# A change to a kernel

A Trainium2 kernel in raw Bass. Each change is traced through the code before it is run; then its result is given, and at the end why.

## The inputs

From the reference program:

~~~python
kernel_name = 'mk_adj_preln_d1_adj_r2_b2a7dd'
_drawn_inputs = setup_inputs
def setup_inputs(seed: int=0):
    np.random.seed(seed)
    _w = jnp.asarray
    def _rec_inputs():
        import jax
        import jax.numpy as jnp
        _gk = jax.random.key(seed)
        x = 7.22e-05 + 1 * jax.random.normal(jax.random.fold_in(_gk, 1), (4096, 512), jnp.float32)
        _a = jax.random.bernoulli(jax.random.fold_in(_gk, 2), 0.00195312, (4096, 4096))
        _a = jnp.logical_or(_a, jnp.swapaxes(_a, -1, -2))
        _a = jnp.logical_or(_a, jnp.eye(4096, dtype=bool))
        _af = _a.astype(jnp.float32)
        adj = _af
        return (x, adj)
    x, adj = _rec_inputs()
    def _L0_gnn_setup():
        import jax, jax.numpy as jnp
        import numpy as np
        N = 4096
        D = 512
        key = jax.random.key(seed)
        ks = jax.random.split(key, 13)
        w_scale = 1.0 / np.sqrt(D)
        inp = {'query': jax.random.normal(ks[0], (N, D), dtype=jnp.float32), 'key': jax.random.normal(ks[1], (N, D), dtype=jnp.float32), 'value': jax.random.normal(ks[2], (N, D), dtype=jnp.float32), 'adj_matrix': jax.random.randint(ks[3], (N, N), 0, 2).astype(jnp.float32), 'Wq': jax.random.normal(ks[4], (D, D), dtype=jnp.float32) * w_scale, 'bq': jax.random.normal(ks[5], (D,), dtype=jnp.float32) * 0.01, 'Wk': jax.random.normal(ks[6], (D, D), dtype=jnp.float32) * w_scale, 'bk': jax.random.normal(ks[7], (D,), dtype=jnp.float32) * 0.01, 'Wv': jax.random.normal(ks[8], (D, D), dtype=jnp.float32) * w_scale, 'bv': jax.random.normal(ks[9], (D,), dtype=jnp.float32) * 0.01, 'Wm': jax.random.normal(ks[10], (D, D), dtype=jnp.float32) * w_scale, 'bm': jax.random.normal(ks[11], (D,), dtype=jnp.float32) * 0.01}
        return inp
    _L0_gnn_all = _L0_gnn_setup()
    _L0_gnn_in = {k: v for k, v in _L0_gnn_all.items() if k in ('key', 'value', 'Wq', 'bq', 'Wk', 'bk', 'Wv', 'bv', 'Wm', 'bm')}
    del _L0_gnn_all
    return {'x': x, 'adj': adj, 'L0_gnn_key': _L0_gnn_in['key'], 'L0_gnn_value': _L0_gnn_in['value'], 'L0_gnn_Wq': _L0_gnn_in['Wq'], 'L0_gnn_bq': _L0_gnn_in['bq'], 'L0_gnn_Wk': _L0_gnn_in['Wk'], 'L0_gnn_bk': _L0_gnn_in['bk'], 'L0_gnn_Wv': _L0_gnn_in['Wv'], 'L0_gnn_bv': _L0_gnn_in['bv'], 'L0_gnn_Wm': _L0_gnn_in['Wm'], 'L0_gnn_bm': _L0_gnn_in['bm']}
def setup_inputs(seed=0):
    import zlib
    import numpy as np
    out = dict(_drawn_inputs(seed))
    spreads = {}
    factors = {'L0_gnn_bq': 64.0, 'L0_gnn_bk': 64.0, 'L0_gnn_bv': 6.089, 'L0_gnn_bm': 5.69}
    for name, (base, spread) in spreads.items():
        noise = np.random.default_rng([zlib.crc32(name.encode()), seed]).standard_normal(out[name].shape)
        drawn = base * np.exp(spread * noise) if base else spread * noise
        out[name] = jnp.asarray(drawn.astype(out[name].dtype))
    for name, factor in factors.items():
        out[name] = (out[name] * factor).astype(out[name].dtype)
    return out
~~~

## The kernel

This version passes the check below. Parts that the changes do not touch are left out, as marked.

~~~python
import concourse.bass as bass
from concourse import mybir
from contextlib import ExitStack
def adjacency_attention(nc, x, adj, key, value, Wq, bq, Wk, bk, Wv, bv, Wm, bm, out):
    fp32 = mybir.dt.float32
    fp16 = mybir.dt.float16
    bf16 = mybir.dt.bfloat16
    i32 = mybir.dt.int32
    ALU = mybir.AluOpType
    ACT = mybir.ActivationFunctionType
    X = mybir.AxisListType.X
    ABSMAX = bass.bass_isa.ReduceOp.absmax
# ... lines 13 to 16 left out
    CW = 512
    CM = CW // P
    NC = M // CW
    NB = N // P
    STEPS = NB * NC
    PASS = 2 * NC
    NPASS = STEPS // PASS
    LAG_P = 9
    LAG_V = 11
    NPAIR = NC // 2
# ... lines 27 to 31 left out
    PSCALE = 16384.0
# ... lines 33 to 35 left out
    with ctx:
        def sb(name, shape, dt=fp32):
# ... lines 38 to 50 left out
        qT = sb("qT", [P, 2, 2, ND, P], fp16)
        pT = sb("pT", [P, 2, 2, CM, P], fp16)
        ph = sb("ph", [P, 2, CW], fp16)
        row = sb("row", [P, 2, D], fp16)
        drop = sb("drop", [P, CW])
# ... lines 56 to 59 left out
        early = sb("early", [P, CW // 2])
# ... lines 61 to 78 left out
        OWN = 3
        unit = sb("unit", [P, OWN, NPAIR])
# ... lines 81 to 88 left out
        S = [bank("S0"), bank("S1")]
# ... lines 90 to 110 left out
        ROUND = {0: [W[0], O[0], O[1], S[0]], 1: [W[0], O[0], O[1], S[0]], 2: [W[0], O[0], O[1], S[1]]}
        B_BANKS = [M1, W[0], O[1], M0]
        def bank_of(n):
            if FILLS[n] == "B":
                return B_BANKS[n - FILLS.index("B")]
# ... lines 116 to 138 left out
        def k_pair(g, half, s, n=1):
            at = (g * 2 + half) * ND * CW + s * CW
            return Kbuf[:, :].bitcast(fp16)[:, at:at + n * CW]
# ... lines 142 to 151 left out
            at = (2 * j + half) * D
            return Vbuf[:, :].bitcast(fp16)[:, at:at + D]
        FIRST_ORDER, SECOND_ORDER = [0, 1, 5, 7, 4, 3, 6, 2], [4, 2, 5, 3, 6, 0, 7, 1]
        FIRST_PROBS, SECOND_PROBS = [2, 3, 4, 5, 6, 7, 0, 1], [6, 7, 2, 3, 0, 1, 4, 5]
# ... lines 156 to 167 stand in the diff
            return (FIRST_ORDER if j % PASS < NC else SECOND_ORDER)[j % NC]
        def probs_group_at(i, j):
            if isinstance(i, int) and i + j // PASS <= 0:
                return j % NC
            return (FIRST_PROBS if j % PASS < NC else SECOND_PROBS)[j % NC]
        def tile_of(i, j):
            return z_slot(j // NC % 2, group_at(i, j))
        def probs_of(i, u):
            return z_slot(u // NC % 2, probs_group_at(i, u))
        def ring(q, h, s):
            at = UNIT * 2 * ND * CW + (q * 4 + h * 2 + s) * CW
            return Kbuf[:, :].bitcast(fp16)[:, at:at + CW]
        def ring_slot(q):
            at = UNIT * 2 * ND * CW + q * 4 * CW
            return Kbuf[:, :].bitcast(fp16)[:, at:at + 4 * CW]
        def z_slot(p, g):
            return Zbuf[:, p, g * CW:(g + 1) * CW]
# ... lines 185 to 187 left out
        mixes = Zbuf[:, 0, 2 * CW:4 * CW]
        qS = ring_slot(MIX_Q).rearrange("p (h s n) -> p h s n", h=2, s=2 * ND)
        XF = M0
        LATE = [W[0], S[0], S[1]]
        CHAIN = {"T1": 3, "T2": 2, "T4": 2, "T3": 3}
        PIECES = [(w, t, s) for w in range(NU) for s in range(2) for t in CHAIN]
        HEAD = {1: (1, 2, 3, 4, 4, 5), 2: (8, 9, 10, 11, 11, 12), 3: (14, 15, 16, 17, 17, 18),
                4: (21, 22, 23, 24, 24, 25), 5: (29, 30, 31, 32, 32, 33), 6: (37, 38, 39, 40, None, 41)}
        def chain_before(m):
            return sum(CHAIN[t] for _, t, _ in PIECES[:m])
# ... lines 198 to 256 left out
        scores_done = sem("scores_done")
        z1_ready = sem("z1_ready")
        abs_ready = sem("abs_ready")
        drop_ready = sem("drop_ready")
# ... lines 261 to 264 left out
        pT_in = [sem(f"pT_in{s}") for s in range(2)]
        pT_spare = [sem(f"pT_spare{s}") for s in range(2)]
        last_row, last_T, last_hi, last_lo = sem("last_row"), sem("last_T"), sem("last_hi"), sem("last_lo")
        p_hi = sem("p_hi")
        p_lo = sem("p_lo")
        pv_done = sem("pv_done")
        split_seen, slot_seen = sem("split_seen"), sem("slot_seen")
# ... lines 272 to 275 left out
        kb_stored, kt_stored = sem("kb_stored"), sem("kt_stored")
        kept_in, kr_in = sem("kept_in"), {q: sem(f"kr_in{q}") for q in RING_Q}
        x_step, kt_hi, kt_lo = sem("x_step"), sem("kt_hi"), sem("kt_lo")
        s_steps, s_made, s_hi, s_ready = sem("s_steps"), sem("s_made"), sem("s_hi"), sem("s_ready")
        p1_mm, unit_mm, p1_ready, mixed, y_ready = sem("p1_mm"), sem("unit_mm"), sem("p1_ready"), sem("mixed"), sem("y_ready")
# ... lines 281 to 285 left out
        def wait(eng, s, v):
            if not (isinstance(v, int) and v <= 0):
                eng.wait_ge(s, v)
        class Step:
            def __init__(self, i, j):
                self.t, self.j, self.c, self.p = PASS * i + j, j, j % NC, (j // NC) % 2
                self.b = 2 * i + j // NC
                fixed = isinstance(i, int)
                t, b = (self.t, self.b) if fixed else (PASS + j, 2 + j // NC)
                late = fixed and i > 0
                self.has_scores = not late or t < STEPS
                self.has_max = t >= 1 and (not late or t - 1 < STEPS)
                self.has_P = t >= LAG_P and (not late or t - LAG_P < STEPS)
                self.has_V = t >= LAG_V and (not late or t - LAG_V < STEPS)
                self.i = i
                def row_at(stage, steady):
                    if fixed and self.t < 42:
                        found = [n + 1 for n in HEAD if HEAD[n][stage] == self.t]
# ... lines 304 to 313 stand in the diff
                self.halves_q = row_at(5, j in (0, NC + 1))
                self.has_next = not late or b + 1 < NB
                self.has_exp = b >= 1 and (not late or b - 1 < NB)
                self.has_out = b >= 2 and (not late or b - 2 < NB)
                self.more_adj = not late or t + ADJ_SLOTS < STEPS
                self.more_x = self.halves_q is not None and (not late or self.halves_q < NB)
                self.pair = NPAIR * 2 * i + (j - LAG_P) // 2
                self.p_turn = PASS // 2 * i + (j - LAG_P + 1) // 2
                self.p_before = PASS // 2 * i + (j - LAG_P) // 2
                self.v_turn = PASS // 2 * i + (j - LAG_V) // 2
                self.g = group_at(i, j)
                self.in_slot = NC * (j // NC) + (self.g if fixed and i == 1 else (FIRST_PROBS, SECOND_PROBS)[j // NC].index(self.g))
                self.strassen = self.has_scores and (not fixed or i >= TWO_FROM)
                self.three = self.strassen and (not fixed or i >= THREE_FROM)
                order = list(range(NU if self.three else 2)) if self.strassen else []
                firsts = {g: (w, n) for w in order for n, g in enumerate(UNITS[w])}
# ... lines 330 to 335 stand in the diff
                if self.unit is not None:
                    self.count = self.before + order.index(self.w)
                    lates = [n for n in range(NC, j) if group_at(i, n) in seconds]
                    self.y_before = 3 * self.before + (order.index(self.w) if j < NC else len(order) + len(lates))
                self.prefetch = self.strassen and (not fixed or i < NPASS - 1)
                self.making = self.t - MAKE_STEP if fixed and MAKE_STEP - 1 <= self.t < MAKE_STEP + 2 * len(PIECES) else None
                self.adj_n = (PASS // ADJ_SLOTS) * i + j // ADJ_SLOTS
        def factor_at(s, what):
            if s.three:
                found = {**KEPT_TWO, **KEPT_THREE}.get((s.w, what))
                turns, passes, loads = TURNS_THREE, s.i - THREE_FROM, {q: (THREE_FROM - TWO_FROM) * len(TURNS_TWO[q]) for q in RING_Q}
            else:
                found = KEPT_TWO.get((s.w, what))
                turns, passes, loads = TURNS_TWO, s.nth, {q: 0 for q in RING_Q}
            if found is not None:
                return found, None
            q = next(q for q in RING_Q if (s.w, what) in turns[q])
            return q, 16 * (loads[q] + len(turns[q]) * passes + turns[q].index((s.w, what)) + 1)
# ... lines 354 to 360 left out
        def second(s):
            u = s.j - LAG_P
            return u % 2 == 1 and not (isinstance(s.t, int) and s.t - LAG_P < SECOND_ROW)
        def spare(u):
            return isinstance(u, int) and u >= STEPS - NC and u // 2 % 2 == 0
        def spares(u):
            return sum(spare(k) for k in range(u % 2, u, 2)) if isinstance(u, int) else 0
        def slot_of(u, turn):
            if spare(u):
                return adjb[:, turn, :].bitcast(fp16).rearrange("p (h m n) -> p h m n", h=2, m=CM)
            return pT[:, turn, :, :, :]
        def landed(eng, u, turn, before):
            if spare(u):
                wait(eng, pT_spare[turn], 16 * (spares(u) + before))
            else:
                wait(eng, pT_in[turn], 16 * (u // 2 - spares(u) + before))
        def own(t, b):
            return isinstance(t, int) and b < OWN
        def unit_of(t, b, p, k):
            return unit[:, b, k:k + 1] if own(t, b) else common[:, 3, k:k + 1]
# ... lines 381 to 385 left out
        def rows_p(s):
            if spare(s.t - LAG_P):
                return qT[:, (s.j - LAG_P) % 2, :, :, :].rearrange("p h s n -> p h (s n)")
            return osb[:, :].bitcast(fp16).rearrange("p (h n) -> p h n", h=2) if second(s) else ph[:, :, :]
        def run(engine, step):
            for i in range(FIRST):
                for j in range(PASS):
                    step(Step(i, j))
            with engine.Fori(FIRST, NPASS - 1) as i:
                for j in range(PASS):
                    step(Step(i, j))
            for j in range(PASS):
# ... lines 398 to 402 left out
        def _(sp):
            def load_adj(b, c, slot):
                sp.dma_start(adjb[:, slot, :], adj[bass.ds(b * P, P), c * CW:(c + 1) * CW])\
# ... lines 406 to 418 left out
            def load_factor(what, q):
                sp.dma_start(ring_slot(q), kt[FACTORS.index(what), :, :]).then_inc(kr_in[q] if q in kr_in else kept_in, 16)
            def h_T(s):
                wait(sp, h_split, s.turned - 1)
                sp.sem_inc(split_seen, 1)
                wait(sp, outp_done, s.turned - 4)
                sp.sem_inc(slot_seen, 1)
# ... lines 426 to 431 left out
            sp.dma_start(Wm_sb, Wm.rearrange("(k p) d -> p k d", p=P)).then_inc(m_in, 16)
            sp.dma_start(Wv_sb, Wv.rearrange("(p k) d -> p k d", k=ND)).then_inc(wv_in, 16)
            load_values([0, 1])
# ... lines 435 to 476 stand in the diff
                        dst = kt[FACTORS.index((w, t)), :, :].rearrange("p (h s n) -> p h s n", h=2, s=2)
                        sp.wait_ge(kt_lo, s.making + 1)
                        sp.dma_start(dst[:, :, part, half * 256:(half + 1) * 256], tb[:, :, :]).then_inc(kt_stored, 16)
                if s.c == 4 and s.has_out and not last_out(s):
                    wait(sp, o_split, s.b - 1)
                    sp.sem_inc(split_seen, 1)
                    if s.has_next:
                        wait(sp, qp_done, s.b + 2)
                        sp.sem_inc(slot_seen, 1)
                    sp.dma_start_transpose(ho[:, :, :, :].rearrange("p h s n -> p (h s) n"), rows).then_inc(o_in, 16)
                if s.halves_q is not None:
                    wait(sp, q_split, s.halves_q - 1)
                    sp.sem_inc(split_seen, 1)
                    wait(sp, scores_done, NC * (s.halves_q - 2))
                    sp.sem_inc(slot_seen, 1)
                    sp.dma_start_transpose(qT[:, 1 - s.p, :, :, :].rearrange("p h s n -> p (h s) n"), rows).then_inc(q_in, 16)
# ... lines 493 to 503 left out
                if s.making is not None:
                    if s.making in range(1, 2 * 3 * NU, 2):
                        w, k = divmod(s.making // 2, 3)
                        factor, g, at = (("B11", UNITS[w][0], 0), ("B21", UNITS[w][0], 2), ("B22", UNITS[w][1], 2))[k]
                        raw = Kbuf[:, :].bitcast(fp16)[:, g * 2 * ND * CW:(g + 1) * 2 * ND * CW]\
                            .rearrange("p (h n) -> p h n", h=2)[:, :, at * CW:(at + 2) * CW]
                        sp.dma_start(kt[FACTORS.index((w, factor)), :, :].rearrange("p (h n) -> p h n", h=2), raw).then_inc(kb_stored, 16)
                if isinstance(s.t, int) and s.t in (43, 44, 45, 48):
                    k = (43, 44, 45, 48).index(s.t)
                    if k == 0:
                        sp.wait_ge(kb_stored, 16 * 3 * NU)
                        sp.wait_ge(x_step, chain_before(8))
                        sp.wait_ge(scores_done, 43)
                    sp.wait_ge(kt_stored, 16 * (28 if k == 3 else 16))
                    load_factor(list(KEPT_TWO)[k], k)
                if isinstance(s.t, int) and s.t in (49, 50):
# ... lines 520 to 526 stand in the diff
                    sp.wait_ge(kb_stored, 16 * 3 * NU)
                    sp.wait_ge(scores_done, s.t)
                    what = list(KEPT_THREE)[s.j - 10]
                    load_factor(what, KEPT_THREE[what])
# ... lines 531 to 542 left out
        def _(pool):
# ... lines 544 to 548 left out
            def identity(nth):
                pool.memset(ident[:, :], 0.0).then_inc(ident_ready, 1)
                pool.wait_ge(ident_ready, 2 * nth - 1)
# ... lines 552 to 588 left out
            def first_row_units(k):
# ... lines 590 to 592 left out
                nc.gpsimd.tensor_scalar(unit[:, 0, k:k + 1], kst[:, 5, k:k + 1], qfirst[:, 2:3], None, ALU.mult)
# ... lines 594 to 627 left out
            def row_mixes(i):
                nth = i - TWO_FROM
                for p, full in enumerate(FULLS):
                    hi, lo = [qT[:, p, h, :, :].rearrange("p s n -> p (s n)") for h in range(2)]
                    wait(pool, q_in, 16 * (2 * i + p))
                    wait(pool, p_lo, PASS * (i - 1) + NC - 2)
# ... lines 634 to 636 left out
                wait(pool, p_lo, PASS * (i - 1) + NC)
                wait(pool, s_steps, 3 * nth + 2)
                nc.gpsimd.tensor_tensor(s1, a21, a22, ALU.add).then_inc(s_steps, 1)
                wait(pool, s_steps, 3 * nth + 3)
                nc.gpsimd.tensor_tensor(s2, s1, a11, ALU.subtract).then_inc(s_made, 1)
                wait(pool, s_made, 2 * nth + 1)
                nc.gpsimd.tensor_tensor(s4, a12, s2, ALU.subtract)
                nc.gpsimd.tensor_tensor(s3, a11, a21, ALU.subtract).then_inc(s_made, 1)
            def step(s):
# ... lines 646 to 682 left out
                if isinstance(s.t, int) and s.t == STEPS - PASS:
                    pool.wait_ge(kt_stored, 16 * 2 * len(PIECES))
# ... lines 685 to 692 left out
        def _(pe):
# ... lines 694 to 734 left out
            def bank_of_next():
                before = last_in_bank(fill)
                if before is not None:
                    by_act = read_by_act(before)
                    pe.wait_ge(start_act if by_act else start_dve, reads(before, by_act))
# ... lines 740 to 792 left out
            def unread(n):
                for _ in range(n):
                    nc.tensor.matmul(S[1][:, 0:P], ident[:, :], ident[:, :], start=True, stop=True)
# ... lines 796 to 814 left out
            sum_over_partitions(S[1][:, :], sum_q).then_inc(aside_mm, 1)
# ... lines 816 to 835 left out
            def landed_factor(s, what):
                q, loads = factor_at(s, what)
                if loads is not None:
                    wait(pe, kr_in[q], loads)
                return q
            def unit_product(ps, lhs, q, start):
                for f in range(2):
                    last = split_product(ps[:, :], [lhs[:, h, f, :] for h in range(2)], [ring(q, h, f) for h in range(2)],
                                         start and f == 0, f == 1, added=not start)
                return last
            def step(s):
                if s.has_scores:
# ... lines 848 to 853 left out
                    if s.unit is None:
                        wait(pe, z1_ready, s.t - 1)
                        for f in range(ND):
                            last = split_product(S[s.j % 2][:, :], [qT[:, s.p, h, f, :] for h in range(2)],
                                                 [k_pair(s.g, h, f) for h in range(2)], f == 0, f == ND - 1)
                        last.then_inc(scores_done, 1)
# ... lines 860 to 866 stand in the diff
                        unit_product(W[0], qS[:, :, 2:4, :], factor_at(s, "T2")[0], True).then_inc(unit_mm, 1)
                        unit_product(S[s.j % 2], qS[:, :, 0:2, :], landed_factor(s, "T1"), True).then_inc(unit_mm, 1)
                    elif s.unit == 2:
                        wait(pe, z1_ready, s.t - 1)
                        unit_product(LATE[s.w], qS[:, :, 4:6, :], landed_factor(s, "T3"), True).then_inc(scores_done, 1)
                    else:
                        wait(pe, z1_ready, s.t - 1)
                        unit_product(LATE[s.w], qT[:, 1, :, 2:4, :], landed_factor(s, "T4"), False).then_inc(scores_done, 1)
# ... lines 875 to 898 left out
                if s.has_V:
                    jw = s.j - LAG_V
                    if isinstance(s.t, int) and s.t - LAG_V >= STEPS - NC:
                        landed(pe, s.t - LAG_V, jw % 2, 1)
                    else:
                        wait(pe, pT_in[jw % 2], 16 * (s.v_turn + 1))
                    if jw % NC == 0:
                        wait(pe, o_split, s.b - 2)
                        if isinstance(s.t, int) and s.t < LAG_V + PASS:
# ... lines 908 to 913 left out
                    for m in range(CM):
                        if s.unit == 0 and m == CM - 1:
                            wait(pe, p1_ready, s.count + 1)
                            unit_product(S[s.j % 2], qT[:, 0, :, 2:4, :], landed_factor(s, "B21"), False).then_inc(scores_done, 1)
                        if s.unit == 1 and m == CM - 1:
                            wait(pe, mixed, 2 * s.count + 2)
                            wait(pe, s_ready, 2 * s.nth + 2)
                            unit_product(S[s.j % 2], qS[:, :, 6:8, :], landed_factor(s, "B22"), False).then_inc(scores_done, 1)
                        tile = probs_group_at(s.i, jw) * CM + m
                        last = split_product(O[(jw // NC) % 2][:, :], [slot_of(s.t - LAG_V, jw % 2)[:, h, m, :] for h in range(2)],
                                             [v_pair(tile, h) for h in range(2)],
                                             jw % NC == 0 and m == 0, jw % NC == NC - 1 and m == CM - 1)
                    last.then_inc(pv_done, 1)
                if s.projected is not None:
                    if isinstance(s.t, int) and s.t < NC:
                        pe.wait_ge(k_small, 4 * NPAIR)
                    elif isinstance(s.t, int) and s.t < PASS:
                        pe.wait_ge(start_dve, reads(FILLS.index("B"), False))
                    project_q(s.projected, s.projected - 4)
                if s.c == 3 and s.has_out and last_out(s):
                    pe.wait_ge(ident_ready, 4)
                    pe.wait_ge(kt_lo, 2 * len(PIECES))
# ... lines 936 to 960 left out
        def _(act):
            for n, b in enumerate((bq, bk, bv)):
                act.dma_start(bias_rows[n:n + 1, :], b.rearrange("(a d) -> a d", a=1)).then_inc(b_in, 16)
            def h_T(n, out_before):
                wait(act, xT_done, n)
                wait(act, outp_done, out_before)
                nc.scalar.activation(ho[:, 0, :, :].rearrange("p s n -> p (s n)"), M0[:, :], ACT.Copy).then_inc(h_hi, 1)
            def q_high(n, p):
                wait(act, qTp_done, n)
                nc.scalar.activation(qT[:, p, 0, :, :].rearrange("p s n -> p (s n)"), M0[:, :], ACT.Copy).then_inc(q_hi, 1)
            fill = 0
            def high_of(dst, scale):
                nonlocal fill
                act.wait_ge(start_mm, fill + 1)
                nc.scalar.activation(dst, bank_of(fill)[:, :], ACT.Copy, scale=scale).then_inc(start_hi, 1)
                fill += 1
            def high_of_pair(dst, scale):
                nonlocal fill
                nc.scalar.activation(dst, pair_of_banks(fill), ACT.Copy, scale=scale).then_inc(start_hi, 2)
# ... lines 980 to 989 left out
            def square_key(g, nth):
                act.wait_ge(k_in[g], 16)
                if nth > 0:
                    act.wait_ge(k_sum, nth)
# ... lines 994 to 996 left out
            def weights_transposed():
                nonlocal fill
                act.wait_ge(k_sum, NC)
                for k in range(0, ND, 2):
                    act.wait_ge(start_mm, fill + 2)
                    nc.scalar.activation(WmT[:, k:k + 2, :].rearrange("p k d -> p (k d)"), pair_of_banks(fill), ACT.Copy).then_inc(start_act, 2)
# ... lines 1003 to 1012 left out
            def high_b_of(k):
                nonlocal fill
                nc.scalar.activation(B_sb[:, 0, k, :], bank_of(fill)[:, :], ACT.Copy, scale=b_scale).then_inc(start_hi, 1)
# ... lines 1016 to 1024 left out
            nc.scalar.activation(qbias[:, :], S[1][:, :], ACT.Copy).then_inc(aside_read, 1)
            act.wait_ge(aside_mm, 2)
            nc.scalar.activation(qk, once, ACT.Copy).then_inc(aside_read, 1)
# ... lines 1028 to 1049 left out
            def value_high(j):
# ... lines 1051 to 1054 left out
                if by_pool(j):
                    act.wait_ge(v_scaled, sum(by_pool(k) for k in range(j + 1)))
                    nc.scalar.activation(v_pair(j, 0), v_stage(j), ACT.Copy).then_inc(v_hi, 1)
                else:
                    nc.scalar.activation(v_pair(j, 0), v_stage(j), ACT.Copy, scale=v_scale).then_inc(v_hi, 1)
            def step(s):
                if s.unit == 0:
                    wait(act, p1_mm, s.count + 1)
                    wait(act, p_lo, PASS * (s.i - 1) + NC + SECOND_PROBS.index(U_SLOTS[s.w]) + 1)
                    nc.scalar.activation(SUM_U[s.w], S[s.j % 2][:, :], ACT.Copy).then_inc(p1_ready, 1)
                if s.has_P:
                    u = s.j - LAG_P
                    if u % 2 == 0:
                        wait(act, exp_done, s.pair + 1)
                    if isinstance(s.t, int) and s.t - LAG_P < SECOND_ROW:
                        wait(act, pT_in[1 - u % 2], 16 * s.p_turn)
                    elif isinstance(s.t, int) and s.t - LAG_P >= STEPS - NC:
                        landed(act, s.t - LAG_P, u % 2, 0)
                    else:
                        wait(act, pT_in[u % 2], 16 * s.p_before)
                    if isinstance(s.t, int) and s.t - LAG_P == SECOND_ROW:
                        in_pairs(act, M // P - 1)
                    nc.scalar.activation(rows_p(s)[:, 0, :], probs_of(s.i, u), ACT.Copy, scale=PSCALE).then_inc(p_hi, 1)
                if s.making is not None and s.making >= 0:
                    half = s.making % 2
                    act.wait_ge(x_step, chain_before(s.making // 2 + 1))
                    wait(act, kt_stored, 16 * s.making)
                    nc.scalar.activation(tb[:, 0, :], XF[:, half * 256:(half + 1) * 256], ACT.Copy).then_inc(kt_hi, 1)
                if isinstance(s.t, int):
# ... lines 1084 to 1086 left out
                        key_high(s.t + FIRST_KEYS)
                    if s.t == B_OUT[0]:
                        high_b(True)
                    if s.t == B_OUT[1]:
# ... lines 1091 to 1096 stand in the diff
                    nc.scalar.activation(drop[:, :], tile_of(s.i, s.j), ACT.Abs).then_inc(abs_ready, 1)
                if s.c % 2 == 0 and s.has_exp:
                    k, pp = probs_group_at(s.i, s.j - NC) // 2, 1 - s.p
                    if s.c == 0:
                        wait(act, smax_ready, s.b)
# ... lines 1102 to 1114 stand in the diff
                    wait(act, xn_ready, s.halves_h)
                    wait(act, rstd_ready, s.halves_h)
                    wait(act, q_in, 16 * (s.halves_h - 2))
                    wait(act, o_in, 16 * (s.halves_h - 4))
                    nc.scalar.activation(row[:, 0, :], xq[:, :], ACT.Copy, scale=rstd[:, 2:3]).then_inc(h_hi, 1)
                if s.c == 3 and s.has_out and last_out(s):
                    act.wait_ge(outp_done, NB - 1)
                    for h in range(2):
                        act.wait_ge(last_T, h + 1)
                        nc.scalar.activation(ho[:, 0, 2 * h:2 * h + 2, :].rearrange("p s n -> p (s n)"), (M0, W[0])[h][:, 0:256],
                                             ACT.Copy).then_inc(last_hi, 1)
                if s.c == 3 and s.has_out and not last_out(s):
                    wait(act, rsum_ready, 3 * (s.b - 1))
                    wait(act, pv_done, NC * (s.b - 1))
                    wait(act, q_in, 16 * (s.b + 1) if s.has_next else 16 * (NB - 1))
                    nc.scalar.activation(row[:, 0, :], O[s.p][:, :], ACT.Copy, scale=rsum[:, 2:3]).then_inc(o_hi, 1)
                if s.halves_q is not None:
# ... lines 1132 to 1136 left out
                    nc.scalar.activation(row[:, 0, :], xq[:, :], ACT.Copy).then_inc(q_hi, 1)
# ... lines 1138 to 1147 left out
        def _(dve):
# ... lines 1149 to 1153 left out
            def normalise(n):
                wait(dve, stats_ready, n)
                nc.vector.tensor_scalar(xq[:, :], xq[:, :], mv[:, 0:1], 0.0, ALU.subtract, ALU.max).then_inc(xn_ready, 1)
# ... lines 1157 to 1188 left out
            def row_units(n, p, a, b, before):
# ... lines 1190 to 1195 left out
                nc.vector.tensor_scalar(unit[:, n - 1, a:b], kst[:, 5, a:b], qst[:, 2:3], None, ALU.mult)
                nc.vector.tensor_scalar(rs[:, p, 0, a:b], kst[:, 3, a:b], qst[:, 3:4], None, ALU.mult).then_inc(units_ready, 1)
                wait(dve, units_ready, before + 1)
# ... lines 1199 to 1202 left out
            def h_low(n):
                wait(dve, h_hi, n)
                nc.vector.scalar_tensor_tensor(out=ho[:, 1, :, :].rearrange("p s n -> p (s n)"), in0=M0[:, :], scalar=1.0,
                                               in1=ho[:, 0, :, :].rearrange("p s n -> p (s n)"),
                                               op0=ALU.mult, op1=ALU.subtract).then_inc(hT_ready, 1)
            def q_low(n, p):
                wait(dve, q_hi, n)
                nc.vector.tensor_tensor(qT[:, p, 1, :, :].rearrange("p s n -> p (s n)"), M0[:, :],
                                        qT[:, p, 0, :, :].rearrange("p s n -> p (s n)"), ALU.subtract).then_inc(q_ready, 1)
# ... lines 1212 to 1262 left out
            def low_of(high, low, scale):
                nonlocal fill
                dve.wait_ge(start_hi, sum(f != "Wm^T" for f in FILLS[:fill + 1]))
                nc.vector.scalar_tensor_tensor(out=low, in0=bank_of(fill)[:, :], scalar=scale, in1=high,
                                               op0=ALU.mult, op1=ALU.subtract).then_inc(start_dve, 1)
                fill += 1
            def low_of_pair(high, low, scale):
                nonlocal fill
                dve.wait_ge(start_hi, sum(f != "Wm^T" for f in FILLS[:fill + 2]))
                nc.vector.scalar_tensor_tensor(out=low, in0=pair_of_banks(fill), scalar=scale, in1=high,
                                               op0=ALU.mult, op1=ALU.subtract).then_inc(start_dve, 2)
# ... lines 1274 to 1284 left out
            nc.vector.tensor_copy(early[:, P:P + 3 * ND].rearrange("p (b k) -> p k b", b=3),
# ... lines 1286 to 1344 left out
            def value_low(j):
                if not by_pool(j):
                    dve.wait_ge(v_hi, j + 1)
                    nc.vector.scalar_tensor_tensor(out=v_pair(j, 1), in0=v_stage(j), scalar=v_scale,
                                                   in1=v_pair(j, 0), op0=ALU.mult, op1=ALU.subtract).then_inc(v_ready, 1)
            def make_factor(m):
                w, t, f = PIECES[m]
                b11, b12, b21, b22 = [[k_pair(g, h, f + at) for h in range(2)] for at in (0, 2) for g in UNITS[w]]
                terms = {"T1": [(b12[0], b11[0], ALU.subtract), (None, b12[1], ALU.add), (None, b11[1], ALU.subtract)],
                         "T2": [(b22[0], None, ALU.subtract), (None, b22[1], ALU.add)],
                         "T4": [(b21[0], None, ALU.subtract), (None, b21[1], ALU.add)],
                         "T3": [(b22[0], b12[0], ALU.subtract), (None, b22[1], ALU.add), (None, b12[1], ALU.subtract)]}
                wait(dve, kt_lo, 2 * m)
                for k, (first, second, op) in enumerate(terms[t]):
                    wait(dve, x_step, chain_before(m) + k)
                    nc.vector.tensor_tensor(XF[:, :], XF[:, :] if first is None else first,
                                            XF[:, :] if second is None else second, op).then_inc(x_step, 1)
            def low_of_mixes(s, k):
# ... lines 1363 to 1368 stand in the diff
                        wait(dve, drop_ready, s.t)
                    q, c = (s.j - 1) // NC % 2, group_at(s.i, s.j - 1)
                    last = tile_of(s.i, s.j - 1)
# ... lines 1372 to 1374 left out
                    if s.c == 0:
                        wait(dve, cmax_ready, s.t)
                        if own(s.t, s.b - 1):
# ... lines 1378 to 1381 left out
                            nc.vector.tensor_tensor(smx[:, q, 0:NPAIR], smx[:, q, 0:NPAIR], unit[:, s.b - 1, :], ALU.mult).then_inc(rowmax_ready, 1)
# ... lines 1383 to 1388 left out
                            nc.vector.tensor_tensor(smx[:, q, 0:NC], cmx[:, q, :], minus8[:, :], ALU.mult).then_inc(rowmax_ready, 1)
                            wait(dve, rowmax_ready, s.b + 2 * OWN)
                            nc.vector.tensor_reduce(smx[:, q, NC + 1:NC + 2], smx[:, q, 0:NC], X, ALU.min).then_inc(smax_ready, 1)
# ... lines 1392 to 1397 stand in the diff
                    nc.vector.tensor_tensor(SUM_U[s.w], W[0][:, :], SUM_U[s.w], ALU.add).then_inc(mixed, 1)
                    wait(dve, unit_mm, 2 * s.count + 2)
                    wait(dve, drop_ready, s.t)
# ... lines 1401 to 1407 stand in the diff
                    elif s.c == 0:
                        wait(dve, units_ready, s.b + 1 if not (isinstance(s.b, int) and s.b == 0) else 0)
                    if isinstance(s.t, int) and NC <= s.t < NC + ND:
# ... lines 1411 to 1414 left out
                    wait(dve, scores_done, s.t + 1)
                    wait(dve, adj_in[s.j % ADJ_SLOTS], 16 * (s.adj_n + 1))
                    wait(dve, p_lo, s.t - PASS - s.j + s.in_slot + 1)
                    wait(dve, drop_ready, s.t)
                    shift = rs[:, r, 3, s.g // 2:s.g // 2 + 1]
                    if not s.unit:
                        nc.vector.scalar_tensor_tensor(out=z, in0=S[s.j % 2][:, :], scalar=shift,
                                                       in1=adjb[:, s.j % ADJ_SLOTS, :], op0=ALU.add, op1=ALU.mult)\
                            .then_inc(z1_ready, 1)
                    else:
                        late = LATE[s.w]
                        bank, other = ((S[s.j % 2], SUM_U[s.w]), (late, SUM_W[s.w]), (late, SUM_U[s.w]))[s.unit - 1]
                        wait(dve, mixed, 2 * s.count + 2)
                        nc.vector.scalar_tensor_tensor(out=z, in0=bank[:, :], scalar=shift, in1=other,
# ... lines 1429 to 1435 stand in the diff
                        widest("K2", 1).then_inc(wide_done, 1)
                    if s.t == 1:
                        key_scales("K2")
                    if s.t == 3:
                        key_scales("K3")
                    if s.t == VB_LARGEST:
                        dve.wait_ge(v_sum, len(V_PARTS))
# ... lines 1443 to 1453 stand in the diff
                    nc.vector.tensor_tensor(tb[:, 1, :], XF[:, half * 256:(half + 1) * 256], tb[:, 0, :], ALU.subtract).then_inc(kt_lo, 1)
                if isinstance(s.t, int) and s.t < NC - FIRST_KEYS:
                    key_low(s.t + FIRST_KEYS)
# ... lines 1457 to 1469 left out
                    value_low(j)
                if s.has_scores:
                    wait(dve, abs_ready, s.t + 1)
                    if s.stats is not None:
# ... lines 1474 to 1481 stand in the diff
                if isinstance(s.t, int) and s.t == B_OUT[1]:
                    low_of_pair(*[B_sb[:, h, 2:4, :].rearrange("p k d -> p (k d)") for h in range(2)], b_scale)
                for j in v_tiles(s, 1):
# ... lines 1485 to 1499 left out
                if s.stats is not None:
                    mean_var()
                if s.halves_h is not None:
                    normalise(s.halves_h)
                if s.making is not None and s.making % 2 == 1 and s.making < 2 * len(PIECES) - 2:
                    make_factor((s.making + 1) // 2)
                if s.c == 3 and s.has_out:
# ... lines 1507 to 1510 left out
                    nc.vector.tensor_scalar(rsum[:, 1:2], rsum[:, 0:1], PSCALE, None, ALU.mult).then_inc(rsum_ready, 1)
                    wait(dve, rsum_ready, 3 * o + 2)
                    nc.vector.reciprocal(rsum[:, 2:3], rsum[:, 1:2]).then_inc(rsum_ready, 1)
                    if last_out(s):
                        dve.wait_ge(rsum_ready, 3 * NB)
                        dve.wait_ge(pv_done, STEPS)
# ... lines 1517 to 1519 left out
                        for h in range(2):
                            dve.wait_ge(last_hi, h + 1)
                            nc.vector.tensor_tensor(ho[:, 1, 2 * h:2 * h + 2, :].rearrange("p s n -> p (s n)"), (M0, W[0])[h][:, 0:256],
                                                    ho[:, 0, 2 * h:2 * h + 2, :].rearrange("p s n -> p (s n)"), ALU.subtract)\
                                .then_inc(last_lo, 1)
                    else:
                        wait(dve, o_hi, o + 1)
                        nc.vector.scalar_tensor_tensor(out=row[:, 1, :], in0=O[q][:, :], scalar=rsum[:, 2:3], in1=row[:, 0, :],
                                                       op0=ALU.mult, op1=ALU.subtract).then_inc(o_split, 1)
                if s.halves_h is not None:
                    wait(dve, h_hi, s.halves_h)
                    wait(dve, rstd_ready, s.halves_h)
                    nc.vector.scalar_tensor_tensor(out=row[:, 1, :], in0=xq[:, :], scalar=rstd[:, 2:3], in1=row[:, 0, :],
                                                   op0=ALU.mult, op1=ALU.subtract).then_inc(h_split, 1)
# ... lines 1534 to 1541 left out
                if s.halves_q is not None:
                    wait(dve, q_hi, s.halves_q)
                    nc.vector.tensor_tensor(row[:, 1, :], xq[:, :], row[:, 0, :], ALU.subtract).then_inc(q_split, 1)
# ... lines 1545 to 1573 left out
    for i, (shape, dtype) in enumerate(_OUTS):
# ... lines 1575 to 1579 left out
~~~

## The check

Each version is built for the chip and then run in the instruction-level simulator with its race detector on. The run must end, and the outputs must be finite and agree with the reference within bounds. A version can fail by a data race, a semaphore race, a deadlock, NaN or inf, wrong values, a read of memory that it has not written, or a refusal by the build. The simulator fills memory that was never written with NaN and refuses most reads of bytes that still belong to an earlier tile. The race detector takes semaphore waits and drains, with what follows from them, as order. Queue order serves between TensorE's matmuls and transposes, except in the row-tile case below; on another engine it does not order a compute instruction's write after an earlier compute instruction's read, whatever the distance. It also counts as data races, when nothing orders them, two engines on one PSUM bank and 32-partition quadrant, reads included; two matmuls from different row tiles of one tiling mode into one bank and quadrant; and two Pool instructions in which different Q7 cores both read or both write the same 16 partitions, the cores being counted from each operand's start partition. A wait on an engine's compute instruction covers its earlier compute instructions. Most reads of SBUF or PSUM bytes last written under another tensor's name are refused, padding included.

## Change 1, to the kernel above

~~~diff
--- before.py
+++ after.py
@@ -156,12 +156,12 @@
         UNIT, NU, MAKE_STEP, FIRST = 4, len(UNITS), 19, 6
         TWO_FROM, THREE_FROM = 3, 5
         RING_Q, MIX_Q = (4, 5, 6), 7
-        KEPT_TWO = {(0, "B11"): 0, (0, "T2"): 1, (1, "B11"): 2, (1, "T2"): 3}
-        KEPT_THREE = {(2, "B11"): -4, (2, "T2"): -3, (2, "B21"): -2, (1, "B22"): -1}
-        TURNS_TWO = {4: [(0, "B21"), (0, "B22"), (1, "B22"), (0, "T4"), (1, "T4")], 5: [(1, "B21"), (1, "T1"), (0, "T3")],
-                     6: [(0, "T1"), (1, "T3")]}
-        TURNS_THREE = {4: [(0, "B21"), (0, "B22"), (2, "B22"), (0, "T4"), (1, "T4")], 5: [(1, "B21"), (1, "T1"), (0, "T3"), (2, "T4")],
-                       6: [(0, "T1"), (2, "T1"), (2, "T3"), (1, "T3")]}
+        KEPT_TWO = {(0, "T2"): 0, (0, "T3"): 1, (0, "T4"): 2, (1, "T2"): 3}
+        KEPT_THREE = {(2, "T2"): -4, (2, "T3"): -3, (2, "T4"): -2, (1, "T3"): -1}
+        TURNS_TWO = {4: [(0, "B11"), (1, "B21"), (1, "T1"), (1, "T4")], 5: [(0, "B21"), (0, "T1"), (1, "B22")],
+                     6: [(1, "B11"), (0, "B22"), (1, "T3")]}
+        TURNS_THREE = {4: [(0, "B11"), (1, "B21"), (2, "B11"), (1, "B22"), (1, "T4")],
+                       5: [(0, "B21"), (0, "T1"), (2, "B21"), (2, "T1")], 6: [(1, "B11"), (0, "B22"), (1, "T1"), (2, "B22")]}
         def group_at(i, j):
             if isinstance(i, int) and i + j // PASS <= 0:
                 return j % NC
@@ -304,10 +304,10 @@
                         return found[0] if found else None
                     if not steady:
                         return None
-                    n = self.b + (3 if self.c >= 5 else 2)
+                    n = self.b + (3 if self.c >= 5 or stage == 0 else 2)
                     return n if not late or n <= NB else None
-                self.stats = row_at(0, self.c == 5)
-                self.halves_h = row_at(1, self.c == 6)
+                self.stats = row_at(0, j in (NC // 2, NC + 5))
+                self.halves_h = row_at(1, j in (NC // 2 + 1, NC + 6))
                 self.turned = row_at(2, self.c == 7)
                 self.projected = row_at(3, self.c == 7)
                 self.scaled = row_at(4, j in (0, NC + 4))
@@ -330,6 +330,7 @@
                 seconds = {g: (w, 3 - n) for w in order for n, g in enumerate(UNITS[w])}
                 self.w, self.unit = (firsts if j < NC else seconds).get(group_at(i, j), (0, None))
                 self.nth = i - TWO_FROM
+                self.early = self.strassen and 2 <= j < NC
                 self.before = 0
                 if self.strassen:
                     self.before = len(order) * (i - THREE_FROM) + 2 * (THREE_FROM - TWO_FROM)
@@ -435,42 +436,50 @@
             sp.wait_ge(dot_done, 1)
             sp.dma_start(xq[:, :], x[P:2 * P, :]).then_inc(x_in, 16)
             sp.dma_start(obias[:, :], bm.partition_broadcast(P)).then_inc(bm_in, 16)
-            FACTOR_STEPS = {3: ((0, "B22"), 4), 4: ((1, "T1"), 5), 5: ((2, "B22"), 4), 8: ((0, "T4"), 4), 9: ((2, "T4"), 5),
-                            10: ((1, "T3"), 6), 11: ((1, "T4"), 4), 12: ((1, "B21"), 5), 13: ((0, "T1"), 6), 15: ((0, "B21"), 4)}
+            AHEAD = {12: ((1, "T4"), 4), 13: ((0, "B21"), 5), 14: ((1, "B11"), 6), 15: ((0, "B11"), 4)}
+            STARTS_TWO = {3: ((0, "T1"), 5), 4: ((1, "T1"), 4), 5: ((1, "T3"), 6), **AHEAD}
+            STARTS_THREE = {3: ((0, "T1"), 5), 4: ((2, "B11"), 4), 5: ((1, "T1"), 6), 6: ((2, "T1"), 5), **AHEAD}
+            INNER_TWO = {2: ((1, "B21"), 4), 3: ((0, "B22"), 6), 4: ((1, "B22"), 5)}
+            INNER_THREE = {2: ((1, "B21"), 4), 3: ((0, "B22"), 6), 4: ((2, "B21"), 5), 5: ((1, "B22"), 4), 6: ((2, "B22"), 6)}
+            def load_probs(s):
+                u = s.j - LAG_P
+                wait(sp, p_lo, s.t - LAG_P + 1)
+                sp.sem_inc(split_seen, 1)
+                turn = s.t - LAG_P
+                if not isinstance(s.t, int) or turn < STEPS - NC:
+                    wait(sp, pv_done, s.t - LAG_P - 1)
+                elif turn >= STEPS - NC + 2:
+                    wait(sp, pv_done, turn - 3)
+                sp.sem_inc(slot_seen, 1)
+                sp.dma_start_transpose(slot_of(turn, u % 2).rearrange("p h m n -> p (h m) n"),
+                                       rows_p(s).rearrange("p h n -> p (h n)"))\
+                    .then_inc(pT_spare[u % 2] if spare(turn) else pT_in[u % 2], 16)
             def step(s):
                 rows = row[:, :, :].rearrange("p h d -> p (h d)")
                 if s.turned is not None and not (isinstance(s.t, int) and s.t < PASS):
                     h_T(s)
-                if s.strassen and s.j in FACTOR_STEPS:
-                    what, q = FACTOR_STEPS[s.j]
-                    what = (1, "B22") if what == (2, "B22") and not s.three else what
-                    if (s.three or what[0] < 2) and (s.prefetch or s.j < 12):
-                        sp.wait_ge(kt_stored, 16 * (2 * len(PIECES) if s.three else 32))
-                        wait(sp, scores_done, s.t)
-                        load_factor(what, q)
+                starts = STARTS_THREE if s.three else STARTS_TWO
+                if s.strassen and s.j in starts and (s.prefetch or s.j < 13):
+                    sp.wait_ge(kt_stored, 16 * (2 * len(PIECES) if s.three else 32))
+                    wait(sp, scores_done, s.t)
+                    load_factor(*starts[s.j])
+                if s.early:
+                    load_probs(s)
+                    inner = INNER_THREE if s.three else INNER_TWO
+                    if s.j in inner:
+                        if s.j == 4 or s.j == 6:
+                            wait(sp, unit_mm, 2 * s.before + s.j - 2)
+                        else:
+                            wait(sp, p1_mm, s.before + {2: 1, 3: 2, 5: 3}[s.j])
+                        load_factor(*inner[s.j])
                 if s.has_scores and s.more_adj:
                     wait(sp, z1_ready, s.t + 1)
                     sp.sem_inc(slot_seen, 1)
                     load_adj(s.b + (s.c + ADJ_SLOTS) // NC, group_at(s.i, s.j + ADJ_SLOTS), s.j % ADJ_SLOTS)
                 if s.turned is not None and isinstance(s.t, int) and s.t < PASS:
                     h_T(s)
-                if s.has_P:
-                    u = s.j - LAG_P
-                    wait(sp, p_lo, s.t - LAG_P + 1)
-                    sp.sem_inc(split_seen, 1)
-                    turn = s.t - LAG_P
-                    if not isinstance(s.t, int) or turn < STEPS - NC:
-                        wait(sp, pv_done, s.t - LAG_P - 1)
-                    elif turn >= STEPS - NC + 2:
-                        wait(sp, pv_done, turn - 3)
-                    sp.sem_inc(slot_seen, 1)
-                    sp.dma_start_transpose(slot_of(turn, u % 2).rearrange("p h m n -> p (h m) n"),
-                                           rows_p(s).rearrange("p h n -> p (h n)"))\
-                        .then_inc(pT_spare[u % 2] if spare(turn) else pT_in[u % 2], 16)
-                if s.three and s.j in (4, 7) or s.strassen and s.j == 6:
-                    w = (4, 6, 7).index(s.j)
-                    wait(sp, unit_mm, 2 * s.before + 2 * w + 2)
-                    load_factor(((2, "T1"), (0, "T3"), (2, "T3"))[w], (6, 5, 6)[w])
+                if s.has_P and not s.early:
+                    load_probs(s)
                 if s.making is not None:
                     if s.making >= 0:
                         (w, t, part), half = PIECES[s.making // 2], s.making % 2
@@ -520,7 +529,7 @@
                     if s.t == 49:
                         sp.wait_ge(x_step, chain_before(16))
                         sp.wait_ge(scores_done, 47)
-                    for what, q in ([((0, "B21"), 4), ((0, "T1"), 6)], [((1, "B21"), 5)])[s.t - 49]:
+                    for what, q in ([((0, "B11"), 4), ((0, "B21"), 5)], [((1, "B11"), 6)])[s.t - 49]:
                         load_factor(what, q)
                 if isinstance(s.t, int) and s.i == THREE_FROM - 1 and 10 <= s.j < 14:
                     sp.wait_ge(kt_stored, 16 * 2 * len(PIECES))
@@ -860,7 +869,7 @@
                     elif s.unit == 0:
                         wait(pe, z1_ready, s.t - 1)
                         pe.wait_ge(kept_in, 16 * (8 if s.three else 4))
-                        unit_product(S[s.j % 2], qT[:, 0, :, 0:2, :], factor_at(s, "B11")[0], True).then_inc(p1_mm, 1)
+                        unit_product(S[s.j % 2], qT[:, 0, :, 0:2, :], landed_factor(s, "B11"), True).then_inc(p1_mm, 1)
                     elif s.unit == 1:
                         wait(pe, z1_ready, s.t - 1)
                         wait(pe, s_ready, 2 * s.nth + 1)
@@ -1091,6 +1100,13 @@
                         high_b(False)
                 for j in v_tiles(s, 0):
                     value_high(j)
+                if s.strassen and s.j == 2:
+                    act.wait_ge(x_step, chain_before(16))
+                    wait(act, scores_done, PASS * s.i)
+                    for k in range(2):
+                        wait(act, s_made, 2 * s.nth + k + 1)
+                        nc.scalar.activation(qS[:, 0, 4 * k:4 * k + 4, :].rearrange("p s n -> p (s n)"), mixes[:, k * CW:(k + 1) * CW], ACT.Copy)\
+                            .then_inc(s_hi, 1)
                 if s.has_scores:
                     wait(act, z1_ready, s.t + 1)
                     wait(act, cmax_ready, s.t)
@@ -1102,13 +1118,6 @@
                     at = Zbuf[:, pp, 2 * k * CW:2 * (k + 1) * CW]
                     nc.scalar.activation(at, at, ACT.Exp, bias=smx[:, pp, NC + 1:NC + 2], scale=unit_of(s.t, s.b - 1, pp, k),
                                          accum_out=psums[:, pp, k:k + 1]).then_inc(exp_done, 1)
-                if s.strassen and s.j == 2:
-                    act.wait_ge(x_step, chain_before(16))
-                    wait(act, scores_done, PASS * s.i)
-                    for k in range(2):
-                        wait(act, s_made, 2 * s.nth + k + 1)
-                        nc.scalar.activation(qS[:, 0, 4 * k:4 * k + 4, :].rearrange("p s n -> p (s n)"), mixes[:, k * CW:(k + 1) * CW], ACT.Copy)\
-                            .then_inc(s_hi, 1)
                 for j in v_tiles(s, 1):
                     value_high(j)
                 if s.halves_h is not None:
@@ -1363,6 +1372,11 @@
                 wait(dve, s_hi, 2 * s.nth + k + 1)
                 high, low = [qS[:, h, 4 * k:4 * k + 4, :].rearrange("p s n -> p (s n)") for h in range(2)]
                 nc.vector.tensor_tensor(low, mixes[:, k * CW:(k + 1) * CW], high, ALU.subtract).then_inc(s_ready, 1)
+            def probs_low(s):
+                u = s.j - LAG_P
+                wait(dve, p_hi, s.t - LAG_P + 1)
+                nc.vector.scalar_tensor_tensor(out=rows_p(s)[:, 1, :], in0=probs_of(s.i, u), scalar=PSCALE,
+                                               in1=rows_p(s)[:, 0, :], op0=ALU.mult, op1=ALU.subtract).then_inc(p_lo, 1)
             def tile_max(s):
                 if s.has_max:
                     if not s.has_scores:
@@ -1392,6 +1406,9 @@
             def step(s):
                 r = s.p
                 z = tile_of(s.i, s.j)
+                if s.strassen and s.j == 3:
+                    for k in range(2):
+                        low_of_mixes(s, k)
                 if s.unit == 1:
                     wait(dve, p1_ready, s.count + 1)
                     wait(dve, unit_mm, 2 * s.count + 1)
@@ -1401,7 +1418,9 @@
                     wait(dve, p_lo, PASS * (s.i - 1) + NC + SECOND_PROBS.index(W_SLOTS[s.w]) + 1)
                     wait(dve, mixed, 2 * s.count + 1)
                     nc.vector.tensor_tensor(SUM_W[s.w], S[s.j % 2][:, :], SUM_U[s.w], ALU.add).then_inc(mixed, 1)
+                if s.early:
                     tile_max(s)
+                    probs_low(s)
                 if s.has_scores:
                     if isinstance(s.t, int) and s.t < NC:
                         dve.wait_ge(first_units, 2 * (s.c // 2 + 1))
@@ -1429,7 +1448,7 @@
                                                        op0=ALU.add, op1=ALU.add).then_inc(y_ready, 1)
                         wait(dve, y_ready, s.y_before + 1)
                         nc.vector.tensor_tensor(z, z, adjb[:, s.j % ADJ_SLOTS, :], ALU.mult).then_inc(z1_ready, 1)
-                if s.unit != 1:
+                if not s.early:
                     tile_max(s)
                 if isinstance(s.t, int):
                     if s.t == 0:
@@ -1443,11 +1462,8 @@
                         nc.vector.tensor_reduce(wmax[:, 4:5], vsum[:, :], X, ALU.max).then_inc(part_max, 1)
                 if s.stats is not None:
                     row_stats(s.stats)
-                if s.has_P:
-                    u = s.j - LAG_P
-                    wait(dve, p_hi, s.t - LAG_P + 1)
-                    nc.vector.scalar_tensor_tensor(out=rows_p(s)[:, 1, :], in0=probs_of(s.i, u), scalar=PSCALE,
-                                                   in1=rows_p(s)[:, 0, :], op0=ALU.mult, op1=ALU.subtract).then_inc(p_lo, 1)
+                if s.has_P and not s.early:
+                    probs_low(s)
                 if s.making is not None and s.making >= 0:
                     dve.wait_ge(kt_hi, s.making + 1)
                     half = s.making % 2
@@ -1474,8 +1490,6 @@
                         wait(dve, bn_ready, s.stats)
                     nc.vector.tensor_scalar(drop[:, :], drop[:, :], *limits_of(s), ALU.is_lt, ALU.mult)\
                         .then_inc(drop_ready, 1)
-                if s.strassen and s.j in (2, 3):
-                    low_of_mixes(s, s.j - 2)
                 if isinstance(s.t, int) and s.t == B_OUT[0]:
                     for k in range(2):
                         low_of(B_sb[:, 0, k, :], B_sb[:, 1, k, :], b_scale)
~~~

### Trace

1. Hunks in diff order.
 - Factor tables: `KEPT_TWO`, `KEPT_THREE`, `TURNS_*` reassign the 21 factors to ring slots -4..6.
 - `row_at`: `stats` and `halves_h` move one step earlier in the first half of a pass (j=4, 5); this touches xq, row.
 - `self.early`: strassen steps with j 2..7.
 - SP: new `AHEAD`, `STARTS_*`, `INNER_*`, `load_probs`. Probability loads precede adjacency loads in early steps; waits on p1_mm and unit_mm.
 - t=49, 50 loads: B11 and B21 into slots 4, 5, then (1,B11) into 6.
 - PE: B11 goes through `landed_factor`.
 - ACT: the qS high halves at j=2 move ahead of `Abs`.
 - DVE: `probs_low` factored out; both `low_of_mixes` at the head of j=3; in early steps `tile_max` and `probs_low` run before the z section; later `tile_max` is guarded by `not s.early`.

2. Units. `UNITS` is not printed. The p1_mm counts {2:1, 3:2, 5:3} and the unit_mm counts at j=4, 6 fit pairs (5,4), (7,6), (3,2) under FIRST_ORDER. PE use in a three-unit pass is then: j2 B11/B21 of 0; j3 B11/B21 of 1; j4 T2, T1, B22 of 0; j5 B11/B21 of 2; j6 T2, T1, B22 of 1; j7 the same of 2; then T3 of 0 at 8, T3 of 2 at 9, T4 of 0 at 10, T4 of 2 at 11, T3 of 1 at 12, T4 of 1 at 14.

3. Do loads match turns? Three-unit slot 4: B11_0 (prefetched j15), B21_1 (j2), B11_2 (j4), B22_1 (j5), T4_1 (j12), equal to TURNS_THREE[4]. Slot 5: B21_0 (j13), T1_0 (j3), B21_2 (j4), T1_2 (j6). Slot 6: B11_1 (j14), B22_0 (j3), T1_1 (j5), B22_2 (j6). Both match. The two-unit slots give B11_0, B21_1, T1_1, T4_1; B21_0, T1_0, B22_1; B11_1, B22_0, T3_1. These match too. At i=5 the offsets are 2*4, 2*3, 2*3 loads, which is right.

4. Is a slot overwritten before its use ends? The j2 inner load into 4 waits p1_mm before+1, which is B11_0 finished. The j3 inner load into 6 waits p1_mm before+2. The j4 inner load into 5 waits unit_mm 2*before+2, which is T1_0. The j5 inner load waits before+3, and j6 waits unit_mm 2*before+4. Starts wait `scores_done` >= t, which covers the B21 or B22 of step t-1. The j15 load into 4 follows T4_1 at j14. No slot has two loads in flight, so the kr_in counts are unambiguous.

5. Kept slots. The three unit-0 factors need kt_stored 16*16 (pieces 0..7, two halves each). (1,T2) part 1 is piece 13, so 28 halves, and `16 * (28 if k == 3 else 16)` covers it. KEPT_THREE loads at j 10..13 of i=4 wait scores_done t and overwrite group 2 after j9 and group 3 after j11. kept_in is awaited in full at unit 0.

6. Could SP lock? `load_probs` at step t waits pv_done >= t-10, which is the V product of PE step t, and that includes the interleaved B21 or B22. For j3, B21_1 is issued in SP's j2; for j4, B22_0 in j3; for j5, B21_2 in j4; for j6 and j7, B22 in j5 and j6. Every load precedes the SP wait that depends on it. At t=50 (1,B11) goes out before step 51. At t=51 the wait for 32 kt stores needs making 31, stored in SP step 50. No cycle.

7. Row pipeline. At j=5 `halves_h` = b+3, and the ACT wait o_in 16*(b-1) covers the o transpose issued at j4. q_in 16*(b+1) covers the q of j0. The x load goes out at j0 and the stats at j4; the wait inside `row_stats` is not printed. After t=42 the first shifted step is t=52, row 9, following row 8 at t=45. Consistent.

8. ACT move. s_made comes from Pool, which needs p_lo to PASS*(i-1)+NC, reached in DVE step j0. DVE's j3 head waits s_hi from ACT j2. PE needs s_ready only at j4. No loop. mixes (parity 0, slots 2 and 3) is read before z of groups 3 and 2 at j5 and j7.

9. DVE order in early steps: what orders `tile_max` after the write of `drop`? The writer is the DVE instruction at the end of step j-1: `nc.vector.tensor_scalar(drop[:, :], drop[:, :], *limits_of(s), ALU.is_lt, ALU.mult)` with `.then_inc(drop_ready, 1)`. The masked maximum of tile j-1 consumes drop: ACT waits `cmax_ready, s.t` before `Abs` overwrites drop, and `tile_max` without scores waits `drop_ready, s.t`. The three lines with the operation itself are left out.

10. Waits ahead of that read. Inside `tile_max` the wait sits under `if not s.has_scores:`, so it is skipped in every early step. The unit 1 block has its own `wait(dve, drop_ready, s.t)`, so j=4, 6 (and 7 with three units) are ordered. Before the change, other steps ran `tile_max` after the z section, whose `wait(dve, drop_ready, s.t)` covered it. Now at j=2 (unit 0) `tile_max` is the first DVE work of the step, with no wait ahead of it. First case: i=3, j=2, t=50. Drop was written by step 49 as its 50th increment, and `wait(dve, drop_ready, 50)` comes only afterwards in the z section.

11. Does another wait cover it? At j=3 `low_of_mixes` waits s_hi, but ACT issued those in its step 2 before `Abs`, and so before DVE wrote drop of step 2. Their own writes to qS are not waited on by DVE either. The wait p_hi in `probs_low` comes after `tile_max`. At j=2 only the tail of step 49 remains: stats, halves_h and the c==3 output are absent there, and `make_factor` with s.making=30 (even) is not called. Some tail lines are left out, but both j=2 and j=3, in all later passes, would need cover. The Trainium skill's VectorE page says the DRAIN does not make a same-engine read-after-write safe; a semaphore or an intervening op removes the stale reads it measured, and the detector accepts only waits and drains.

12. `probs_low` early: it waits p_hi, which ACT raises before its own `Abs`. Its p_lo increments stay in order, and the W_SLOTS waits see the same number of finished probabilities as before. Closed.

13. Weighing: the factor schedule, ring reuse and SP order hold. The moved `tile_max` loses its drop_ready wait at j=2, 3 and others, a read-after-write on drop within VectorE that exists on every schedule from t=50 on. The expected first failure is a data race. Remaining doubt lies in the three unprinted lines of `tile_max`, though the conditional wait beside them suggests that they hold none.

Verdict before the run: it fails with a data race (chance of passing: 13 in 100).

### Result

The version failed with a data race.

~~~text
RaceCondition: Single-core race (core 0)
READ(drop) without proper synchronization with prior op WRITE(drop) which is DVE instruction #570, but this READ is only synchronized with DVE instructions through #567.
Prior Instruction I-9372 : DVE TensorScalarPtr wait:S[abs_ready]>=50 out=[dt.float32@drop_set:[[512, 128], [1, 512]]] in=[dt.float32@drop_set:[[512, 128], [1, 512]], dt.float32@common_set+4:[[16, 128], [1, 1]], dt.float32@common_set+8:[[16, 128], [1, 1]]] op0=AluOpType.is_lt reverse0=False op1=AluOpType.mult reverse1=False apply_transpose=False is_tensor_scalar_addr=False is_scalar_tensor_tensor=False is_tensor_tensor_scan=False negate_second_output=False  update:S[drop_ready]++1
Current Instruction I-9373 : DVE TENSOR_TENSOR_REDUCE_ADD_MAX out=[dt.float32@Zbuf_set+512:[[8192, 128], [1, 512]], dt.float32@cmx_set+1:[[16, 128], [1, 1]]] in=[dt.float32@drop_set:[[512, 128], [1, 512]], dt.float32@Zbuf_set+512:[[8192, 128], [1, 512]], -340000000000000000000000000000000000000, 1] isa_opcode=174 verify=True op_name=TENSOR_TENSOR_REDUCE_ADD_MAX rd1_en=True subdim=0 shape=CustomDveShape.TTSS imm2=0.0 row=2 perf_max=0 stateful=False 
~~~

## Trying a fix

Step 10 of the trace found this: I-9373 is the early `tile_max` at t=50, reading `drop` from DVE #570 (I-9372, update `drop_ready`), while DVE is synchronized only through #567. A repair can supply the `drop_ready` wait, `s.t`, before `tile_max` in every early step.

~~~diff
--- before.py
+++ after.py
@@ -1420,4 +1420,5 @@
                     nc.vector.tensor_tensor(SUM_W[s.w], S[s.j % 2][:, :], SUM_U[s.w], ALU.add).then_inc(mixed, 1)
                 if s.early:
+                    wait(dve, drop_ready, s.t)
                     tile_max(s)
                     probs_low(s)
~~~

The wait reaches the masking write of step t-1, and with it the earlier write of the same tile in `Zbuf`, at j=2 to 7 in the fixed and looped passes alike. That increment is already issued when the step begins, so no deadlock arises, and no count changes. The remaining risk is a second fault from the earlier `probs_low`, the regrouped `low_of_mixes`, the row pipeline or the factor loads, parts of which rest on left-out lines. Chance of passing: 77 in 100.

The patched version passed the check.

The run confirms the fault and that one `drop_ready` wait closes it; the patched version was not run on a chip. The patch cures the fault and keeps the early `tile_max` and `probs_low`. "in every early step" is too wide for what was missing: unit 1 steps already run `wait(dve, drop_ready, s.t)`, so there the new wait repeats it. No other printed place needs mending. The factor schedule and the row shift were not tested alone.

## Why change 1 failed

The deciding rule is the check's: on VectorE, queue order does not serve, so a read needs a semaphore wait or a drain behind an earlier write by the same engine. Before the change, the unit 0 step at t=50 had that order only because the z section's wait ran first.

The Trainium skill's VectorE page reports measured stale reads of a scalar operand and of the writer's tail, and says that the DRAIN does not make such a read safe. The read here takes the whole tile from its first column. It was not run on a chip, so whether it would read stale data there is open.

The trace in hindsight. The verdict before the run was right, and step 10 decided it. Step 9 took the read of `drop` from the waits around it, since the operation's lines are left out; the message's `in=[dt.float32@drop_set...` settles that. Step 11's doubt about left-out tail lines of step 49 is settled too, as the reader directly follows the writer. Step 2 inferred `UNITS` from the wait counts, and the ring-slot accounting of steps 3 and 4 leans on it; the patched version, which changes none of those loads, agrees with it. Step 10 covers j=4, 6 and, with three units, 7 by the unit 1 wait; step 13's "others" fits j=5 and, in passes with two units, j=7.

To carry over. When a change moves a read above another section of the same step, list the waits in that section and check that the read's writer, even the instruction just before it on the same engine (TensorE's own queue order apart), is still covered by a wait or a drain ahead of the new place.
